# A change to a kernel

A Trainium2 kernel in Tile for eight cores. Each change is traced through the code before it is run; then its result is given, and at the end why.

## The inputs

From the reference program:

~~~python
kernel_name = 'mk_sandwich_d1_jaxref_r8_2ba04a'
~~~

The reference program's inputs, by name, type and shape, before any split over the cores:

~~~text
L0_attn_x: bfloat16 [4, 256, 512]
L0_attn_wq: bfloat16 [512, 512]
L0_attn_wk: bfloat16 [512, 128]
L0_attn_wv: bfloat16 [512, 128]
L0_attn_wo: bfloat16 [512, 512]
L0_ffn_W_base: bfloat16 [512, 512]
L0_ffn_b_base: bfloat16 [512]
L0_ffn_W_gate: bfloat16 [8, 512]
L0_ffn_A: bfloat16 [8, 16, 512]
L0_ffn_B: bfloat16 [8, 512, 16]
~~~

## The kernel

This version passes the check below.

~~~python
import numpy as np
import ml_dtypes
import concourse.bass as bass
from concourse import mybir
from concourse.libnrt import PhysicalAddress, get_dma_mask_from_physical, logical_to_physical_core_id
BF = mybir.dt.bfloat16
F32 = mybir.dt.float32
ALU = mybir.AluOpType
ACT = mybir.ActivationFunctionType
AX = mybir.AxisListType
EPS = 1e-5
NEG = -1e30
P = 128
def input_shard_spec():
    return {"L0_attn_x": (("core_a", "core_b"), None, None)}
def _rope_np():
    freqs = 1.0 / 10000.0 ** (np.arange(0, 16, 2, dtype=np.float32) / 16)
    ang = np.outer(np.arange(256, dtype=np.float32), freqs)
    return np.cos(ang), np.sin(ang)
def _tables():
    cos, sin = _rope_np()
    d = np.arange(P) % 16
    C = cos[:, d // 2].T
    S = sin[:, d // 2].T
    perm = np.zeros((P, 2, 2, P), np.float32)
    for g in range(2):
        for j in range(4):
            for u in range(2):
                for e in range(16):
                    row = 16 * (4 * g + j)
                    col = 32 * j + 16 * u + e
                    perm[row + e, g, 0, col] = 1.0
                    perm[row + (e ^ 1), g, 1, col] = -1.0 if e % 2 == 0 else 1.0
    shared = np.concatenate([C, S, perm.reshape(P, 512)], axis=1)
    sg = np.where(d % 2 == 0, -1.0, 1.0)[:, None]
    per = []
    for h in range(2):
        lo, hi = (0, 192) if h == 0 else (64, 128)
        toks = np.concatenate([np.arange(lo, lo + 64), np.arange(hi, hi + 64)])
        half = (np.arange(P) % 32) // 16
        csq = np.where(half[:, None] == 0, C[:, toks], sg * S[:, toks])
        key = np.arange(P)[:, None]
        mA = (key <= toks[None, :64]).astype(np.float32)
        mB = (key + 128 <= toks[None, 64:]).astype(np.float32)
        mq = np.where(np.arange(256)[None, :] <= toks[:, None], 0.0, NEG)
        per.append(np.concatenate([csq, mA, mB, mq], axis=1))
    bf = ml_dtypes.bfloat16
    return shared.astype(bf), np.concatenate(per, axis=0).astype(bf)
def kernel(tc, ins, outs):
    nc = tc.nc
    x, out = ins["L0_attn_x"], outs[0]
    sh_np, per_np = _tables()
    sh_d = nc.inline_tensor(sh_np, name="tab_shared")
    per_d = nc.inline_tensor(per_np, name="tab_per")
    with tc.sbuf_pool(name="w", bufs=1) as wp, tc.psum_pool(name="pp", bufs=2) as pp, \
            tc.psum_pool(name="po", bufs=1) as op_, tc.psum_pool(name="pm", bufs=2) as pm, \
            tc.manual_schedule():
        def sb(name, shape, dt=F32):
            return wp.tile(shape, dt, name=name)
        def pair():
            return pp.tile([P, 1024], F32, name="pair")
        def bank():
            return pm.tile([P, 512], F32, name="bank")
        def bankb():
            return bank()[:].bitcast(BF)
        nc.scalar.preload_act_table_set("natural_log_exp_and_others")
        xt = sb("xt", [P, 2, 512], BF)
        wq = sb("wq", [P, 4, 512], BF)
        wqs = ins["L0_attn_wq"][:, :].rearrange("(p k) n -> p k n", k=4)
        wk = sb("wk", [P, 4, 128], BF)
        wv = sb("wv", [P, 4, 128], BF)
        tab = sb("tab", [P, 1024], BF)
        ptab = sb("ptab", [P, 256], BF)
        nc.sync.dma_start(out=xt[:, 0, :], in_=x[0, 0:128, :])
        nc.scalar.dma_start(out=xt[:, 1, :], in_=x[0, 128:256, :])
        nc.sync.dma_start(out=wq[:, 0:2, :], in_=wqs[:, 0:2, :])
        nc.scalar.dma_start(out=wq[:, 2:4, :], in_=wqs[:, 2:4, :])
        nc.scalar.dma_start(out=wk[:], in_=ins["L0_attn_wk"][:, :].rearrange("(p k) n -> p k n", k=4))
        nc.scalar.dma_start(out=tab[:], in_=sh_d[:, :])
        hs = nc.sync.partition_id() % 2
        ha = nc.scalar.partition_id() % 2
        nc.sync.dma_start(out=ptab[:], in_=per_d[bass.ds(hs * 128, 128), 0:256])
        nc.sync.dma_start(out=wv[:], in_=ins["L0_attn_wv"][:, :].rearrange("(p k) n -> p k n", k=4))
        Ct, St = tab[:, 0:256], tab[:, 256:512]
        perm = tab[:, 512:1024].rearrange("p (g v c) -> p g v c", g=2, v=2)
        csq, mA, mB = ptab[:, 0:128], ptab[:, 128:192], ptab[:, 192:256]
        wo = sb("wo", [P, 4, 512], BF)
        nc.sync.dma_start(out=wo[:], in_=ins["L0_attn_wo"][:, :].rearrange("(c p) n -> p c n", p=P))
        xw = sb("xw", [P, 512], BF)
        nc.sync.dma_start(out=xw[0:64, :], in_=x[0, bass.ds(hs * 64, 64), :])
        nc.sync.dma_start(out=xw[64:128, :], in_=x[0, bass.ds(192 - hs * 64, 64), :])
        wb = sb("wb", [P, 4, 512], BF)
        nc.sync.dma_start(out=wb[:], in_=ins["L0_ffn_W_base"][:, :].rearrange("(k p) n -> p k n", p=P))
        aa = sb("aa", [P, 512], BF)
        nc.sync.dma_start(out=aa[:], in_=ins["L0_ffn_A"][:, :, :].rearrange("e r d -> (e r) d"))
        wg = sb("wg", [8, 512], BF)
        nc.sync.dma_start(out=wg[:], in_=ins["L0_ffn_W_gate"][:, :])
        bl = sb("bl", [P, 4, 8, 16], BF)
        for k in range(4):
            nc.sync.dma_start(out=bl[:, k, :, :], in_=ins["L0_ffn_B"][:, :, :].rearrange("e (k p) r -> k p e r", p=P)[k])
        bb = sb("bb", [P, 512], BF)
        nc.sync.dma_start(out=bb[:], in_=ins["L0_ffn_b_base"][:].unsqueeze(0).to_broadcast([P, 512]))
        wz = sb("wz", [P, 512], BF)
        nc.vector.memset(wz[:], 0.0)
        epst = sb("epst", [P, 1])
        nc.vector.memset(epst[:], EPS)
        ones = sb("ones", [P, 2], BF)
        nc.vector.memset(ones[:, 0:1], 1.0)
        nc.vector.memset(ones[:, 1:2], -1.0 / 512)
        ev = [sb(f"ev{r}", [P, 512], BF) for r in range(1, 8)]
        for e in ev:
            nc.vector.memset(e[:], 0.0)
        def dummies(n, m=512):
            t = bank()
            for _ in range(n):
                nc.tensor.matmul(t[:, 0:m], lhsT=wz[:, 0:128], rhs=wz[:, 0:m], start=True, stop=True)
        dummies(9)
        ident = sb("ident", [P, P], BF)
        nc.gpsimd.memset(ident[:], 0.0)
        nc.gpsimd.affine_select(out=ident[:], in_=ident[:], compare_op=ALU.not_equal, fill=1.0, base=0, pattern=[[-1, P]], channel_multiplier=1)
        tie = sb("tie", [P, 136], BF)
        nc.gpsimd.iota(tie[:, 128:136], pattern=[[-1, 8]], base=7, channel_multiplier=0, allow_small_or_imprecise_dtypes=True)
        nc.gpsimd.memset(tie[:, 0:128], 0.0)
        nc.gpsimd.tensor_scalar(out=tie[:], in0=tie[:], scalar1=2.0 ** -16, scalar2=0.0, op0=ALU.mult, op1=ALU.add)
        v1 = sb("v1", [P, 2, 8, 17], BF)
        nc.gpsimd.memset(v1[:, :, :, 16:17], 1.0)
        pB = sb("pB", [P, 4, 8, 128], BF)
        nc.gpsimd.memset(pB[:, :, :, 0:64], 0.0)
        with tc.collective(replica_groups=[list(range(8))], shared_outs=[e[:] for e in ev], sems=7) as cc:
            wqr = sb("wqr", [P, 4, 4, 8, 2, 16], BF)
            def qsrc(k):
                return wq[:, k, :].rearrange("p (a r d) -> p r a d", a=8, r=4)
            def swap(k):
                for b in range(2):
                    nc.scalar.copy(out=wqr[:, k, :, :, 1, :].rearrange("p r a (i b) -> p r a i b", b=2)[:, :, :, :, b],
                                   in_=qsrc(k).rearrange("p r a (i b) -> p r a i b", b=2)[:, :, :, :, 1 - b])
            for k in range(3):
                nc.gpsimd.tensor_copy(out=wqr[:, k, :, :, 0, :], in_=qsrc(k))
            mv1 = [sb(f"mv1{t}", [P, 2]) for t in range(2)]
            rs1 = [sb(f"rs1{t}", [P, 1]) for t in range(2)]
            xn = sb("xn", [P, 2, 512], BF)
            xv = xn[:].rearrange("p t (d k) -> p t k d", k=4)
            xnT = sb("xnT", [P, 4, 256], BF)
            xqT = sb("xqT", [P, 4, 128], BF)
            def stats(t):
                st = sb(f"st{t}", [P, 6])
                nc.vector.bn_stats(st[:], xt[:, t, :])
                nc.vector.bn_aggr(mv1[t][:], st[:])
                ln = sb(f"ln1{t}", [P, 1])
                nc.scalar.activation(out=ln[:], in_=mv1[t][:, 1:2], func=ACT.Ln, bias=epst[:], scale=1.0)
                nc.scalar.activation(out=rs1[t][:], in_=ln[:], func=ACT.Exp, scale=-0.5)
            def normx(t):
                nc.vector.tensor_scalar(out=xn[:, t, :], in0=xt[:, t, :], scalar1=mv1[t][:, 0:1], scalar2=rs1[t][:], op0=ALU.subtract, op1=ALU.mult)
            def tr(t):
                psb = bankb()[:, 0:512].rearrange("p (k n) -> p k n", k=4)
                for k in range(4):
                    nc.tensor.transpose(psb[:, k, :], xv[:, t, k, :], ident[:])
                nc.vector.tensor_copy(out=xnT[:, :, 128 * t:128 * (t + 1)], in_=psb)
                off = ha * 64 if t == 0 else 64 - ha * 64
                nc.scalar.copy(out=xqT[:, :, 64 * t:64 * t + 64], in_=psb[:, :, bass.ds(off, 64)])
            stats(0)
            swap(0)
            stats(1)
            normx(0)
            normx(1)
            swap(1)
            tr(0)
            nc.vector.tensor_copy(out=wqr[:, 3, :, :, 0, :], in_=qsrc(3))
            swap(2)
            tr(1)
            swap(3)
            kp = pair()
            for k in range(4):
                nc.tensor.matmul(kp[:, 0:256], lhsT=wk[:, k, :], rhs=xnT[:, k, :], start=(k == 0), stop=(k == 3))
            kC = sb("kC", [P, 256], BF)
            kS = sb("kS", [P, 256], BF)
            nc.vector.tensor_tensor(out=kC[:], in0=kp[:, 0:256], in1=Ct, op=ALU.mult)
            nc.vector.tensor_tensor(out=kS[:], in0=kp[:, 0:256], in1=St, op=ALU.mult)
            q32 = sb("q32", [P, 2, 4, 128], BF)
            k32 = sb("k32", [P, 2, 256], BF)
            qp = pair()
            def qproj(g):
                dst = qp[:, 512 * g:512 * g + 512].rearrange("p (r q) -> p r q", r=4)
                for r in range(4):
                    for k in range(4):
                        nc.tensor.matmul(dst[:, r, :], lhsT=wqr[:, k, r, 4 * g:4 * g + 4].rearrange("p j v d -> p (j v d)"), rhs=xqT[:, k, :], start=(k == 0), stop=(k == 3))
                nc.vector.tensor_tensor(out=q32[:, g, :, :], in0=dst, in1=csq.unsqueeze(1).to_broadcast([P, 4, 128]), op=ALU.mult)
            qproj(0)
            for g in range(2):
                o = kp[:, 512 + 256 * g:768 + 256 * g]
                nc.tensor.matmul(o, lhsT=perm[:, g, 0, :], rhs=kC[:], start=True, stop=False)
                nc.tensor.matmul(o, lhsT=perm[:, g, 1, :], rhs=kS[:], start=False, stop=True)
            nc.scalar.copy(out=k32[:], in_=kp[:, 512:1024].rearrange("p (g n) -> p g n", g=2))
            qproj(1)
            po = op_.tile([P, 1024], F32, name="po")
            pog = po[:].rearrange("p (g n) -> p g n", g=2)
            pA = sb("pA", [P, 4, 8, 128], BF)
            on = sb("on", [P, 2, 2, 128], BF)
            oT = sb("oT", [P, 4, 128], BF)
            rda = sb("rda", [P, 2, 2, 8])
            def sA(j, g, t):
                js = slice(32 * j, 32 * j + 32)
                nc.tensor.matmul(t[:, 512 * g:512 * g + 512], lhsT=k32[js, g, 0:128], rhs=q32[js, g, :, :], start=True, stop=True)
            def sB(i):
                t = pair()
                for g in range(2):
                    for jj in range(2):
                        j = 2 * i + jj
                        js = slice(32 * j, 32 * j + 32)
                        nc.tensor.matmul(t[:, 512 * jj + 256 * g:512 * jj + 256 * g + 256], lhsT=k32[js, g, 128:256], rhs=q32[js, g, :, 64:128], start=True, stop=True)
                return t
            def eA(j, t, gs=(0, 2)):
                n = gs[1] - gs[0]
                nc.scalar.activation(out=pA[:, j, 4 * gs[0]:4 * gs[1], :], in_=t[:, 512 * gs[0]:512 * gs[1]].rearrange("p (r q) -> p r q", q=128), func=ACT.Exp, scale=0.25)
                sl = pA[:, j, 4 * gs[0]:4 * gs[1], 0:64]
                nc.vector.tensor_tensor(out=sl, in0=sl, in1=mA.unsqueeze(1).to_broadcast([P, 4 * n, 64]), op=ALU.mult)
            def eB(i, t):
                dst = pB[:, 2 * i:2 * i + 2, :, 64:128].rearrange("p j h q -> p (j h) q")
                nc.scalar.activation(out=dst, in_=t[:].rearrange("p (h q) -> p h q", q=64), func=ACT.Exp, scale=0.25)
                nc.vector.tensor_tensor(out=dst, in0=dst, in1=mB.unsqueeze(1).to_broadcast([P, 16, 64]), op=ALU.mult)
            def av(j, gs=(0, 1)):
                for g in gs:
                    for r in range(4):
                        o = pog[:, g, 17 * (4 * j + r):17 * (4 * j + r) + 17]
                        nc.tensor.matmul(o, lhsT=pA[:, j, 4 * g + r, :], rhs=v1[:, 0, 4 * g + j, :], start=True, stop=False, skip_group_check=True)
                        nc.tensor.matmul(o, lhsT=pB[:, j, 4 * g + r, :], rhs=v1[:, 1, 4 * g + j, :], start=False, stop=True, skip_group_check=True)
            def flip(i):
                psb = bankb()[:, 0:256].rearrange("p (g q) -> p g q", g=2)
                for g in range(2):
                    nc.tensor.transpose(psb[:, g, :], on[:, g, i, :], ident[:])
                nc.vector.tensor_copy(out=oT[:].rearrange("p (g i) q -> p g i q", g=2)[:, :, i, :], in_=psb)
            def norm(i):
                src = pog[:, :, 136 * i:136 * i + 136].rearrange("p g (h e) -> p g h e", e=17)
                nc.vector.reciprocal(rda[:, i, :, :].unsqueeze(3), src[:, :, :, 16:17])
                nc.vector.tensor_tensor(out=on[:, :, i, :].rearrange("p g (h e) -> p g h e", e=16), in0=src[:, :, :, 0:16], in1=rda[:, i, :, :].unsqueeze(3).to_broadcast([P, 2, 8, 16]), op=ALU.mult)
                flip(i)
            wbc = sb("wbc", [P, 5, 512], BF)
            agT = sb("agT", [P, 4, 136], BF)
            wmu = sb("wmu", [P, 5])
            def wmean():
                t = bank()
                for dc in range(4):
                    for oc in range(4):
                        nc.tensor.matmul(t[:, dc:dc + 1], lhsT=wb[:, oc, 128 * dc:128 * dc + 128], rhs=ones[:, 1:2], start=(oc == 0), stop=(oc == 3))
                for k in range(4):
                    nc.tensor.matmul(t[:, 4:5], lhsT=bl[:, k, :, :].rearrange("p e r -> p (e r)"), rhs=ones[:, 1:2], start=(k == 0), stop=(k == 3))
                nc.vector.tensor_copy(out=wmu[:], in_=t[:, 0:5])
            def wT(dc):
                psb = bankb()[:, 0:512]
                for oc in range(4):
                    src = wb[:, oc, 128 * dc:128 * dc + 128] if dc < 4 else bl[:, oc, :, :].rearrange("p e r -> p (e r)")
                    nc.tensor.transpose(psb[:, 128 * oc:128 * oc + 128], src, ident[:])
                return psb
            def wTe(dc, psb, act=False):
                if act:
                    nc.scalar.activation(out=wbc[:, dc, :], in_=psb, func=ACT.Identity, bias=wmu[:, dc:dc + 1], scale=1.0)
                else:
                    nc.vector.tensor_scalar(out=wbc[:, dc, :], in0=psb, scalar1=wmu[:, dc:dc + 1], scalar2=None, op0=ALU.add)
            def agx():
                psb = bankb()[:, 0:544].rearrange("p (k n) -> p k n", k=4)
                for dc in range(4):
                    nc.tensor.transpose(psb[:, dc, 0:128], aa[:, 128 * dc:128 * dc + 128], ident[:])
                    nc.tensor.transpose(psb[:, dc, 128:136], wg[:, 128 * dc:128 * dc + 128], ident[0:8, 0:8])
                nc.vector.tensor_copy(out=agT[:], in_=psb)
            woc = sb("woc", [P, 4, 512], BF)
            wom = sb("wom", [P, 4])
            def pool_mean(dst, src, n, name):
                cur, w = src, 256
                while w >= 1:
                    nxt = sb(f"{name}{w}", [P, n, w])
                    nc.gpsimd.tensor_tensor(out=nxt[:], in0=cur[:, :, 0:w], in1=cur[:, :, w:2 * w], op=ALU.add)
                    cur, w = nxt, w // 2
                nc.gpsimd.tensor_scalar(out=dst, in0=cur[:, :, 0], scalar1=-1.0 / 512, scalar2=0.0, op0=ALU.mult, op1=ALU.add)
            pool_mean(wom[:], wo, 4, "wos")
            for c in range(4):
                nc.gpsimd.tensor_scalar(out=woc[:, c, :], in0=wo[:, c, :], scalar1=wom[:, c:c + 1], scalar2=1.0, op0=ALU.add, op1=ALU.mult)
            bsum = sb("bsum", [P, 1])
            pool_mean(bsum[:], bb[:].unsqueeze(1), 1, "bbs")
            bc = sb("bc", [P, 512], BF)
            nc.gpsimd.tensor_scalar(out=bc[:], in0=bb[:], scalar1=bsum[:], scalar2=1.0, op0=ALU.add, op1=ALU.mult)
            mvo = sb("mvo", [P, 2])
            xc = sb("xc", [P, 512])
            def own():
                sto = sb("sto", [P, 6])
                nc.vector.bn_stats(sto[:], xw[:])
                nc.vector.bn_aggr(mvo[:], sto[:])
                nc.vector.tensor_scalar(out=xc[:], in0=xw[:], scalar1=mvo[:, 0:1], scalar2=None, op0=ALU.subtract)
            t0, t1 = pair(), pair()
            sA(0, 0, t0)
            sA(0, 1, t0)
            sA(1, 0, t1)
            sA(1, 1, t1)
            vp = bank()
            for c in range(2):
                for k in range(4):
                    nc.tensor.matmul(vp[:, 128 * c:128 * c + 128], lhsT=xnT[:, k, 128 * c:128 * c + 128], rhs=wv[:, k, :], start=(k == 0), stop=(k == 3))
            eA(0, t0)
            nc.scalar.copy(out=v1[:, :, :, 0:16], in_=vp[:, 0:256].rearrange("p (c g d) -> p c g d", c=2, d=16))
            eA(1, t1)
            b0 = sB(0)
            agx()
            eB(0, b0)
            t2 = pair()
            sA(2, 0, t2)
            sA(2, 1, t2)
            own()
            eA(2, t2)
            b1 = sB(1)
            av(0)
            av(1)
            norm(0)
            eB(1, b1)
            t3 = pair()
            sA(3, 0, t3)
            sA(3, 1, t3)
            wmean()
            w0 = wT(0)
            wTe(0, w0)
            eA(3, t3, (0, 1))
            av(2)
            av(3, (0,))
            eA(3, t3, (1, 2))
            dummies(2)
            av(3, (1,))
            norm(1)
            flag = sb("flag", [1, 1], mybir.dt.int32)
            def safe_flag():
                a = sb("fl_a", [P, 32])
                src = rda[:].rearrange("p i g h -> p (i g h)")
                nc.gpsimd.tensor_scalar(out=a[:], in0=src, scalar1=2.0 ** -60, scalar2=None, op0=ALU.is_ge)
                b = sb("fl_b", [P, 32])
                nc.gpsimd.tensor_scalar(out=b[:], in0=src, scalar1=2.0 ** 60, scalar2=None, op0=ALU.is_le)
                c = sb("fl_c", [P, 32], BF)
                nc.gpsimd.tensor_tensor(out=c[:], in0=a[:], in1=b[:], op=ALU.mult)
                return c
            def sq_rstd(src, name, scale=1.0, bias=0.0):
                junk = sb(name + "_junk", [P, 512], BF)
                ss = sb(name + "_ss", [P, 1])
                nc.scalar.activation(out=junk[:], in_=src, func=ACT.Square, scale=scale, accum_out=ss[:])
                ln = sb(name + "_l", [P, 1])
                nc.scalar.activation(out=ln[:], in_=ss[:], func=ACT.Ln, bias=epst[:], scale=1.0 / 512)
                rs = sb(name + "_r", [P, 1])
                nc.scalar.activation(out=rs[:], in_=ln[:], func=ACT.Exp, scale=-0.5, bias=bias)
                return ln, rs
            mine = sb("mine", [P, 512], BF)
            def tail(tag, prep):
                big = pair()
                ps, pr = big[:, 0:512], big[:, 512:1024]
                for i, c in enumerate((0, 2, 1, 3)):
                    nc.tensor.matmul(ps, lhsT=oT[:, c, :], rhs=woc[:, c, :], start=(i == 0), stop=(i == 3))
                if prep:
                    w = [wT(1)]
                    wTe(1, w[0])
                    w.append(wT(2))
                    wTe(2, w[1])
                _, r1 = sq_rstd(ps, tag + "n1")
                u = sb(tag + "u", [P, 512], BF)
                nc.vector.scalar_tensor_tensor(out=u[:], in0=ps, scalar=r1[:], in1=xc[:], op0=ALU.mult, op1=ALU.add)
                ph = pair()
                nc.tensor.matmul(ph[:, 0:136], lhsT=ident[:], rhs=tie[:], start=True, stop=False)
                if prep:
                    w.append(wT(3))
                    wTe(3, w[2], act=True)
                ln2, r2 = sq_rstd(u[:], tag + "n2")
                s2 = sb(tag + "s2", [P, 1])
                nc.scalar.activation(out=s2[:], in_=ln2[:], func=ACT.Exp, scale=0.5)
                uT = sb(tag + "uT", [P, 4, 128], BF)
                psb = bankb()[:, 0:512]
                for k in range(4):
                    nc.tensor.transpose(psb[:, 128 * k:128 * k + 128], u[:, 128 * k:128 * k + 128], ident[:])
                nc.vector.tensor_copy(out=uT[:], in_=psb.rearrange("p (k n) -> p k n", k=4))
                x1 = sb(tag + "x1", [P, 512])
                nc.gpsimd.tensor_scalar(out=x1[:], in0=u[:], scalar1=mvo[:, 0:1], scalar2=1.0, op0=ALU.add, op1=ALU.mult)
                b2 = sb(tag + "b2", [P, 1])
                nc.gpsimd.tensor_scalar(out=b2[:], in0=ln2[:], scalar1=-0.5, scalar2=0.0, op0=ALU.mult, op1=ALU.add)
                ds = sb(tag + "ds", [P, 128], BF)
                nc.gpsimd.tensor_scalar(out=ds[:], in0=ident[:], scalar1=s2[:], scalar2=0.0, op0=ALU.mult, op1=ALU.add)
                for k in range(4):
                    nc.tensor.matmul(ph[:, 0:136], lhsT=uT[:, k, :], rhs=agT[:, k, :], start=False, stop=(k == 3))
                if prep:
                    w.append(wT(4))
                lg = ph[:, 128:136]
                m8 = sb(tag + "m8", [P, 8])
                nc.vector.max(m8[:], lg)
                nb = sb(tag + "nb", [P, 1])
                nc.vector.tensor_scalar(out=nb[:], in0=m8[:, 0:1], scalar1=r2[:], scalar2=-1.0, op0=ALU.mult, op1=ALU.mult)
                e8 = sb(tag + "e8", [P, 8])
                nc.scalar.activation(out=e8[:], in_=lg, func=ACT.Exp, scale=r2[:], bias=nb[:])
                if prep:
                    wTe(4, w[3], act=True)
                em = sb(tag + "em", [P, 8])
                es = sb(tag + "es", [P, 1])
                nc.vector.scalar_tensor_tensor(out=em[:], in0=lg, scalar=m8[:, 1:2], in1=e8[:], op0=ALU.is_ge, op1=ALU.mult, accum_out=es[:])
                nc.vector.reciprocal(es[:], es[:])
                hw = sb(tag + "hw", [P, 8, 16], BF)
                nc.vector.scalar_tensor_tensor(out=hw[:], in0=ph[:, 0:128].rearrange("p (e r) -> p e r", e=8), scalar=es[:], in1=em[:].unsqueeze(2).to_broadcast([P, 8, 16]), op0=ALU.mult, op1=ALU.mult)
                for k in range(4):
                    nc.tensor.matmul(pr, lhsT=uT[:, k, :], rhs=wbc[:, k, :], start=(k == 0), stop=False)
                nc.tensor.matmul(pr, lhsT=ds[:], rhs=bc[:], start=False, stop=False)
                psb = bankb()
                nc.tensor.transpose(psb[:, 0:128], hw[:].rearrange("p e r -> p (e r)"), ident[:])
                hT = sb(tag + "hT", [P, 128], BF)
                nc.vector.tensor_copy(out=hT[:], in_=psb[:, 0:128])
                nc.tensor.matmul(pr, lhsT=hT[:], rhs=wbc[:, 4, :], start=False, stop=True)
                if prep:
                    fc = safe_flag()
                    pf = bank()
                    nc.tensor.matmul(pf[0:1, 0:32], lhsT=ones[:, 0:1], rhs=fc[:], start=True, stop=True)
                    with nc.allow_low_precision(reason="counts up to 4096"):
                        nc.vector.tensor_reduce(out=flag[:], in_=pf[0:1, 0:32], op=ALU.add, axis=AX.X)
                _, r3 = sq_rstd(pr, tag + "n3", scale=r2[:], bias=b2[:])
                nc.vector.scalar_tensor_tensor(out=mine[:], in0=pr, scalar=r3[:], in1=x1[:], op0=ALU.mult, op1=ALU.add)
            tail("", True)
            good = nc.values_load(flag[0:1, 0:1], min_val=0, max_val=32 * P)
            with tc.If(good < 32 * P):
                mq = sb("mq", [P, 256], BF)
                nc.sync.dma_start(out=mq[:], in_=per_d[bass.ds(hs * 128, 128), 256:512])
                for i in range(2):
                    for g in range(2):
                        for h8 in range(8):
                            j, r = 2 * i + h8 // 4, h8 % 4
                            js = slice(32 * j, 32 * j + 32)
                            t = bank()
                            nc.tensor.matmul(t[:, 0:256], lhsT=q32[js, g, r, :], rhs=k32[js, g, :], start=True, stop=True)
                            sm = sb("f_sm", [P, 256])
                            nc.vector.tensor_tensor(out=sm[:], in0=t[:, 0:256], in1=mq[:], op=ALU.add)
                            mx = sb("f_mx", [P, 1])
                            nc.vector.tensor_reduce(out=mx[:], in_=sm[:], op=ALU.max, axis=AX.X)
                            nc.vector.tensor_scalar(out=mx[:], in0=mx[:], scalar1=-0.25, scalar2=None, op0=ALU.mult)
                            pq = sb("f_pq", [P, 256], BF)
                            den = sb("f_den", [P, 1])
                            nc.scalar.activation(out=pq[:], in_=sm[:], func=ACT.Exp, scale=0.25, bias=mx[:], accum_out=den[:])
                            psb = bankb()[:, 0:256]
                            for c in range(2):
                                nc.tensor.transpose(psb[:, 128 * c:128 * c + 128], pq[:, 128 * c:128 * c + 128], ident[:])
                            pT = sb("f_pT", [P, 256], BF)
                            nc.vector.tensor_copy(out=pT[:], in_=psb)
                            o = pog[:, g, 16 * h8:16 * h8 + 16]
                            for c in range(2):
                                nc.tensor.matmul(o, lhsT=pT[:, 128 * c:128 * c + 128], rhs=v1[:, c, 4 * g + j, 0:16], start=(c == 0), stop=(c == 1))
                            nc.vector.reciprocal(den[:], den[:])
                            nc.vector.tensor_scalar(out=on[:, g, i, 16 * h8:16 * h8 + 16], in0=o, scalar1=den[:], scalar2=None, op0=ALU.mult)
                    flip(i)
                tail("f_", False)
            ob = out[:, :, :].rearrange("b (c p) f -> b c p f", p=64)
            nc.sync.dma_start(out=ob[0, 0], in_=mine[0:64, :])
            nc.scalar.dma_start(out=ob[0, 3], in_=mine[64:128, :])
            for arm in tc.SwitchCoreId([mybir.EngineType.Pool], n=256):
                rank = arm.logical % 8
                phys = [logical_to_physical_core_id(arm.logical - rank + r, arm.node_id_4, trn_type="TRN2") for r in range(8)]
                masks = [get_dma_mask_from_physical(q, phys[0]) for q in phys]
                if rank:
                    pa = PhysicalAddress.from_phys(phys[0])
                    cc.remote_dma(ev[rank - 1][:], mine[:], remote_sem=cc.sems[rank - 1], pid=pa.pnc, routing_id=pa.rid, dma_engine_mask=masks[rank])
                else:
                    cc.wait_entry_barrier(synchronizes=[e[:] for e in ev])
                    for r in range(1, 8):
                        cc.wait_inc(cc.sems[r - 1], bin(masks[r]).count("1"), acquire=[ev[r - 1][:]])
        for n, r in enumerate((1, 2, 3, 4, 6, 5, 7)):
            eng = nc.sync if n % 2 == 0 else nc.scalar
            e = ev[r - 1]
            if r % 2:
                eng.dma_start(out=out[r // 2, 64:192, :], in_=e[:])
            else:
                eng.dma_start(out=ob[r // 2, 0], in_=e[0:64, :])
                eng.dma_start(out=ob[r // 2, 3], in_=e[64:128, :])
~~~

## The check

Each version is built for the chip and then run in the instruction-level simulator with its race detector on. The run must end, and the outputs must be finite and agree with the reference within bounds. A version can fail by a data race, a semaphore race, a deadlock, NaN or inf, wrong values, a read of memory that it has not written, or a refusal by the build. The simulator fills memory that was never written with NaN and refuses most reads of bytes that still belong to an earlier tile. Tile gives a tile its slot at its first write; tiles of one tag take their slots in the order in which the code first writes them, while other ready work may be reordered; a deadlock over slots is found when the kernel is built.

## Change 1, to the kernel above

~~~diff
--- before.py
+++ after.py
@@ -35,8 +35,7 @@
     sg = np.where(d % 2 == 0, -1.0, 1.0)[:, None]
     per = []
     for h in range(2):
-        lo, hi = (0, 192) if h == 0 else (64, 128)
-        toks = np.concatenate([np.arange(lo, lo + 64), np.arange(hi, hi + 64)])
+        toks = 2 * np.arange(P) + h
         half = (np.arange(P) % 32) // 16
         csq = np.where(half[:, None] == 0, C[:, toks], sg * S[:, toks])
         key = np.arange(P)[:, None]
@@ -76,19 +75,17 @@
         nc.sync.dma_start(out=wq[:, 0:2, :], in_=wqs[:, 0:2, :])
         nc.scalar.dma_start(out=wq[:, 2:4, :], in_=wqs[:, 2:4, :])
         nc.scalar.dma_start(out=wk[:], in_=ins["L0_attn_wk"][:, :].rearrange("(p k) n -> p k n", k=4))
-        nc.scalar.dma_start(out=tab[:], in_=sh_d[:, :])
         hs = nc.sync.partition_id() % 2
         ha = nc.scalar.partition_id() % 2
         nc.sync.dma_start(out=ptab[:], in_=per_d[bass.ds(hs * 128, 128), 0:256])
-        nc.sync.dma_start(out=wv[:], in_=ins["L0_attn_wv"][:, :].rearrange("(p k) n -> p k n", k=4))
-        Ct, St = tab[:, 0:256], tab[:, 256:512]
+        nc.sync.dma_start(out=tab[:], in_=sh_d[:, :])
         perm = tab[:, 512:1024].rearrange("p (g v c) -> p g v c", g=2, v=2)
         csq, mA, mB = ptab[:, 0:128], ptab[:, 128:192], ptab[:, 192:256]
         wo = sb("wo", [P, 4, 512], BF)
         nc.sync.dma_start(out=wo[:], in_=ins["L0_attn_wo"][:, :].rearrange("(c p) n -> p c n", p=P))
+        nc.sync.dma_start(out=wv[:], in_=ins["L0_attn_wv"][:, :].rearrange("(p k) n -> p k n", k=4))
         xw = sb("xw", [P, 512], BF)
-        nc.sync.dma_start(out=xw[0:64, :], in_=x[0, bass.ds(hs * 64, 64), :])
-        nc.sync.dma_start(out=xw[64:128, :], in_=x[0, bass.ds(192 - hs * 64, 64), :])
+        nc.sync.dma_start(out=xw[:], in_=x[0].rearrange("(p two) n -> p two n", two=2)[:, bass.ds(hs, 1), :])
         wb = sb("wb", [P, 4, 512], BF)
         nc.sync.dma_start(out=wb[:], in_=ins["L0_ffn_W_base"][:, :].rearrange("(k p) n -> p k n", p=P))
         aa = sb("aa", [P, 512], BF)
@@ -130,12 +127,15 @@
             wqr = sb("wqr", [P, 4, 4, 8, 2, 16], BF)
             def qsrc(k):
                 return wq[:, k, :].rearrange("p (a r d) -> p r a d", a=8, r=4)
-            def swap(k):
-                for b in range(2):
-                    nc.scalar.copy(out=wqr[:, k, :, :, 1, :].rearrange("p r a (i b) -> p r a i b", b=2)[:, :, :, :, b],
-                                   in_=qsrc(k).rearrange("p r a (i b) -> p r a i b", b=2)[:, :, :, :, 1 - b])
-            for k in range(3):
-                nc.gpsimd.tensor_copy(out=wqr[:, k, :, :, 0, :], in_=qsrc(k))
+            def plain(eng, k):
+                eng.tensor_copy(out=wqr[:, k, :, :, 0, :], in_=qsrc(k))
+            def swap(cp, k, b):
+                cp(out=wqr[:, k, :, :, 1, :].rearrange("p r a (i b) -> p r a i b", b=2)[:, :, :, :, b],
+                   in_=qsrc(k).rearrange("p r a (i b) -> p r a i b", b=2)[:, :, :, :, 1 - b])
+            plain(nc.gpsimd, 0)
+            plain(nc.gpsimd, 1)
+            sc = nc.scalar.copy
+            vc = nc.vector.tensor_copy
             mv1 = [sb(f"mv1{t}", [P, 2]) for t in range(2)]
             rs1 = [sb(f"rs1{t}", [P, 1]) for t in range(2)]
             xn = sb("xn", [P, 2, 512], BF)
@@ -156,26 +156,29 @@
                 for k in range(4):
                     nc.tensor.transpose(psb[:, k, :], xv[:, t, k, :], ident[:])
                 nc.vector.tensor_copy(out=xnT[:, :, 128 * t:128 * (t + 1)], in_=psb)
-                off = ha * 64 if t == 0 else 64 - ha * 64
-                nc.scalar.copy(out=xqT[:, :, 64 * t:64 * t + 64], in_=psb[:, :, bass.ds(off, 64)])
+                nc.scalar.copy(out=xqT[:, :, 64 * t:64 * t + 64].unsqueeze(3), in_=psb.rearrange("p k (i two) -> p k i two", two=2)[:, :, :, bass.ds(ha, 1)])
             stats(0)
-            swap(0)
+            swap(sc, 0, 0)
             stats(1)
             normx(0)
+            plain(nc.vector, 2)
             normx(1)
-            swap(1)
+            swap(sc, 0, 1)
+            swap(sc, 1, 0)
             tr(0)
-            nc.vector.tensor_copy(out=wqr[:, 3, :, :, 0, :], in_=qsrc(3))
-            swap(2)
+            plain(nc.vector, 3)
+            swap(sc, 1, 1)
             tr(1)
-            swap(3)
+            dummies(2)
+            swap(vc, 3, 0)
+            swap(vc, 3, 1)
+            swap(sc, 2, 0)
+            swap(sc, 2, 1)
             kp = pair()
             for k in range(4):
                 nc.tensor.matmul(kp[:, 0:256], lhsT=wk[:, k, :], rhs=xnT[:, k, :], start=(k == 0), stop=(k == 3))
-            kC = sb("kC", [P, 256], BF)
-            kS = sb("kS", [P, 256], BF)
-            nc.vector.tensor_tensor(out=kC[:], in0=kp[:, 0:256], in1=Ct, op=ALU.mult)
-            nc.vector.tensor_tensor(out=kS[:], in0=kp[:, 0:256], in1=St, op=ALU.mult)
+            kCS = sb("kCS", [P, 2, 256], BF)
+            nc.vector.tensor_tensor(out=kCS[:], in0=kp[:, 0:256].unsqueeze(1).to_broadcast([P, 2, 256]), in1=tab[:, 0:512].rearrange("p (v n) -> p v n", v=2), op=ALU.mult)
             q32 = sb("q32", [P, 2, 4, 128], BF)
             k32 = sb("k32", [P, 2, 256], BF)
             qp = pair()
@@ -188,9 +191,13 @@
             qproj(0)
             for g in range(2):
                 o = kp[:, 512 + 256 * g:768 + 256 * g]
-                nc.tensor.matmul(o, lhsT=perm[:, g, 0, :], rhs=kC[:], start=True, stop=False)
-                nc.tensor.matmul(o, lhsT=perm[:, g, 1, :], rhs=kS[:], start=False, stop=True)
+                nc.tensor.matmul(o, lhsT=perm[:, g, 0, :], rhs=kCS[:, 0, :], start=True, stop=False)
+                nc.tensor.matmul(o, lhsT=perm[:, g, 1, :], rhs=kCS[:, 1, :], start=False, stop=True)
             nc.scalar.copy(out=k32[:], in_=kp[:, 512:1024].rearrange("p (g n) -> p g n", g=2))
+            wom = sb("wom", [P, 4])
+            for c in (0, 2):
+                wj = sb(f"wj{c}", [P, 512], BF)
+                nc.vector.tensor_scalar(out=wj[:], in0=wo[:, c, :], scalar1=-1.0 / 512, scalar2=0.0, op0=ALU.mult, op1=ALU.add, accum_out=wom[:, c:c + 1])
             qproj(1)
             po = op_.tile([P, 1024], F32, name="po")
             pog = po[:].rearrange("p (g n) -> p g n", g=2)
@@ -198,22 +205,25 @@
             on = sb("on", [P, 2, 2, 128], BF)
             oT = sb("oT", [P, 4, 128], BF)
             rda = sb("rda", [P, 2, 2, 8])
-            def sA(j, g, t):
-                js = slice(32 * j, 32 * j + 32)
-                nc.tensor.matmul(t[:, 512 * g:512 * g + 512], lhsT=k32[js, g, 0:128], rhs=q32[js, g, :, :], start=True, stop=True)
+            def sA(i, g):
+                t = pair()
+                for jj in range(2):
+                    js = slice(64 * i + 32 * jj, 64 * i + 32 * jj + 32)
+                    nc.tensor.matmul(t[:, 512 * jj:512 * jj + 512], lhsT=k32[js, g, 0:128], rhs=q32[js, g, :, :], start=True, stop=True)
+                return t
             def sB(i):
                 t = pair()
                 for g in range(2):
                     for jj in range(2):
-                        j = 2 * i + jj
-                        js = slice(32 * j, 32 * j + 32)
+                        js = slice(64 * i + 32 * jj, 64 * i + 32 * jj + 32)
                         nc.tensor.matmul(t[:, 512 * jj + 256 * g:512 * jj + 256 * g + 256], lhsT=k32[js, g, 128:256], rhs=q32[js, g, :, 64:128], start=True, stop=True)
                 return t
-            def eA(j, t, gs=(0, 2)):
-                n = gs[1] - gs[0]
-                nc.scalar.activation(out=pA[:, j, 4 * gs[0]:4 * gs[1], :], in_=t[:, 512 * gs[0]:512 * gs[1]].rearrange("p (r q) -> p r q", q=128), func=ACT.Exp, scale=0.25)
-                sl = pA[:, j, 4 * gs[0]:4 * gs[1], 0:64]
-                nc.vector.tensor_tensor(out=sl, in0=sl, in1=mA.unsqueeze(1).to_broadcast([P, 4 * n, 64]), op=ALU.mult)
+            def eA(i, g, t, jjs=(0, 2)):
+                n = jjs[1] - jjs[0]
+                dst = pA[:, 2 * i + jjs[0]:2 * i + jjs[1], 4 * g:4 * g + 4, :]
+                nc.scalar.activation(out=dst, in_=t[:, 512 * jjs[0]:512 * jjs[1]].rearrange("p (j r q) -> p j r q", q=128, r=4), func=ACT.Exp, scale=0.25)
+                sl = dst[:, :, :, 0:64]
+                nc.vector.tensor_tensor(out=sl, in0=sl, in1=mA.unsqueeze(1).unsqueeze(1).to_broadcast([P, n, 4, 64]), op=ALU.mult)
             def eB(i, t):
                 dst = pB[:, 2 * i:2 * i + 2, :, 64:128].rearrange("p j h q -> p (j h) q")
                 nc.scalar.activation(out=dst, in_=t[:].rearrange("p (h q) -> p h q", q=64), func=ACT.Exp, scale=0.25)
@@ -224,16 +234,19 @@
                         o = pog[:, g, 17 * (4 * j + r):17 * (4 * j + r) + 17]
                         nc.tensor.matmul(o, lhsT=pA[:, j, 4 * g + r, :], rhs=v1[:, 0, 4 * g + j, :], start=True, stop=False, skip_group_check=True)
                         nc.tensor.matmul(o, lhsT=pB[:, j, 4 * g + r, :], rhs=v1[:, 1, 4 * g + j, :], start=False, stop=True, skip_group_check=True)
-            def flip(i):
+            def flip(i, gs=(0, 1)):
                 psb = bankb()[:, 0:256].rearrange("p (g q) -> p g q", g=2)
-                for g in range(2):
+                for g in gs:
                     nc.tensor.transpose(psb[:, g, :], on[:, g, i, :], ident[:])
-                nc.vector.tensor_copy(out=oT[:].rearrange("p (g i) q -> p g i q", g=2)[:, :, i, :], in_=psb)
-            def norm(i):
-                src = pog[:, :, 136 * i:136 * i + 136].rearrange("p g (h e) -> p g h e", e=17)
-                nc.vector.reciprocal(rda[:, i, :, :].unsqueeze(3), src[:, :, :, 16:17])
-                nc.vector.tensor_tensor(out=on[:, :, i, :].rearrange("p g (h e) -> p g h e", e=16), in0=src[:, :, :, 0:16], in1=rda[:, i, :, :].unsqueeze(3).to_broadcast([P, 2, 8, 16]), op=ALU.mult)
-                flip(i)
+                sl = slice(gs[0], gs[-1] + 1)
+                nc.vector.tensor_copy(out=oT[:].rearrange("p (g i) q -> p g i q", g=2)[:, sl, i, :], in_=psb[:, sl, :])
+            def norm(i, gs=(0, 1)):
+                sl, n = slice(gs[0], gs[-1] + 1), len(gs)
+                src = pog[:, sl, 136 * i:136 * i + 136].rearrange("p g (h e) -> p g h e", e=17)
+                rd = rda[:, i, sl, :].unsqueeze(3)
+                nc.vector.reciprocal(rd, src[:, :, :, 16:17])
+                nc.vector.tensor_tensor(out=on[:, sl, i, :].rearrange("p g (h e) -> p g h e", e=16), in0=src[:, :, :, 0:16], in1=rd.to_broadcast([P, n, 8, 16]), op=ALU.mult)
+                flip(i, gs)
             wbc = sb("wbc", [P, 5, 512], BF)
             agT = sb("agT", [P, 4, 136], BF)
             wmu = sb("wmu", [P, 5])
@@ -263,21 +276,20 @@
                     nc.tensor.transpose(psb[:, dc, 128:136], wg[:, 128 * dc:128 * dc + 128], ident[0:8, 0:8])
                 nc.vector.tensor_copy(out=agT[:], in_=psb)
             woc = sb("woc", [P, 4, 512], BF)
-            wom = sb("wom", [P, 4])
-            def pool_mean(dst, src, n, name):
-                cur, w = src, 256
-                while w >= 1:
-                    nxt = sb(f"{name}{w}", [P, n, w])
-                    nc.gpsimd.tensor_tensor(out=nxt[:], in0=cur[:, :, 0:w], in1=cur[:, :, w:2 * w], op=ALU.add)
-                    cur, w = nxt, w // 2
-                nc.gpsimd.tensor_scalar(out=dst, in0=cur[:, :, 0], scalar1=-1.0 / 512, scalar2=0.0, op0=ALU.mult, op1=ALU.add)
-            pool_mean(wom[:], wo, 4, "wos")
-            for c in range(4):
+            cur, w = wo[:].rearrange("p (a b) n -> p a b n", b=2)[:, :, 1, :], 256
+            while w >= 1:
+                nxt = sb(f"wos{w}", [P, 2, w])
+                nc.gpsimd.tensor_tensor(out=nxt[:], in0=cur[:, :, 0:w], in1=cur[:, :, w:2 * w], op=ALU.add)
+                cur, w = nxt, w // 2
+            nc.gpsimd.tensor_scalar(out=wom[:].rearrange("p (a b) -> p a b", b=2)[:, :, 1], in0=cur[:, :, 0], scalar1=-1.0 / 512, scalar2=0.0, op0=ALU.mult, op1=ALU.add)
+            for c in (0, 2, 1, 3):
                 nc.gpsimd.tensor_scalar(out=woc[:, c, :], in0=wo[:, c, :], scalar1=wom[:, c:c + 1], scalar2=1.0, op0=ALU.add, op1=ALU.mult)
             bsum = sb("bsum", [P, 1])
-            pool_mean(bsum[:], bb[:].unsqueeze(1), 1, "bbs")
             bc = sb("bc", [P, 512], BF)
-            nc.gpsimd.tensor_scalar(out=bc[:], in0=bb[:], scalar1=bsum[:], scalar2=1.0, op0=ALU.add, op1=ALU.mult)
+            def bias():
+                bj = sb("bj", [P, 512], BF)
+                nc.vector.tensor_scalar(out=bj[:], in0=bb[:], scalar1=-1.0 / 512, scalar2=0.0, op0=ALU.mult, op1=ALU.add, accum_out=bsum[:])
+                nc.gpsimd.tensor_scalar(out=bc[:], in0=bb[:], scalar1=bsum[:], scalar2=1.0, op0=ALU.add, op1=ALU.mult)
             mvo = sb("mvo", [P, 2])
             xc = sb("xc", [P, 512])
             def own():
@@ -285,44 +297,46 @@
                 nc.vector.bn_stats(sto[:], xw[:])
                 nc.vector.bn_aggr(mvo[:], sto[:])
                 nc.vector.tensor_scalar(out=xc[:], in0=xw[:], scalar1=mvo[:, 0:1], scalar2=None, op0=ALU.subtract)
-            t0, t1 = pair(), pair()
-            sA(0, 0, t0)
-            sA(0, 1, t0)
-            sA(1, 0, t1)
-            sA(1, 1, t1)
+            def warm(n):
+                for _ in range(n):
+                    nc.tensor.matmul(po[:, 272:512], lhsT=wz[:, 0:128], rhs=wz[:, 0:240], start=True, stop=True, skip_group_check=True)
+            a00 = sA(0, 0)
             vp = bank()
             for c in range(2):
                 for k in range(4):
                     nc.tensor.matmul(vp[:, 128 * c:128 * c + 128], lhsT=xnT[:, k, 128 * c:128 * c + 128], rhs=wv[:, k, :], start=(k == 0), stop=(k == 3))
-            eA(0, t0)
-            nc.scalar.copy(out=v1[:, :, :, 0:16], in_=vp[:, 0:256].rearrange("p (c g d) -> p c g d", c=2, d=16))
-            eA(1, t1)
+            nc.vector.tensor_copy(out=v1[:, :, :, 0:16], in_=vp[:, 0:256].rearrange("p (c g d) -> p c g d", c=2, d=16))
+            a01 = sA(0, 1)
+            eA(0, 0, a00)
             b0 = sB(0)
             agx()
+            own()
+            eA(0, 1, a01)
+            warm(4)
+            a10 = sA(1, 0)
             eB(0, b0)
-            t2 = pair()
-            sA(2, 0, t2)
-            sA(2, 1, t2)
-            own()
-            eA(2, t2)
+            wmean()
+            w0 = wT(0)
             b1 = sB(1)
+            warm(4)
             av(0)
             av(1)
+            eA(1, 0, a10)
             norm(0)
+            a11 = sA(1, 1)
             eB(1, b1)
-            t3 = pair()
-            sA(3, 0, t3)
-            sA(3, 1, t3)
-            wmean()
-            w0 = wT(0)
             wTe(0, w0)
-            eA(3, t3, (0, 1))
-            av(2)
+            warm(4)
+            av(2, (0,))
             av(3, (0,))
-            eA(3, t3, (1, 2))
-            dummies(2)
+            bias()
+            eA(1, 1, a11, (0, 1))
+            av(2, (1,))
+            eA(1, 1, a11, (1, 2))
+            norm(1, (0,))
+            warm(2)
             av(3, (1,))
-            norm(1)
+            norm(1, (1,))
             flag = sb("flag", [1, 1], mybir.dt.int32)
             def safe_flag():
                 a = sb("fl_a", [P, 32])
@@ -442,9 +456,10 @@
                             nc.vector.tensor_scalar(out=on[:, g, i, 16 * h8:16 * h8 + 16], in0=o, scalar1=den[:], scalar2=None, op0=ALU.mult)
                     flip(i)
                 tail("f_", False)
-            ob = out[:, :, :].rearrange("b (c p) f -> b c p f", p=64)
-            nc.sync.dma_start(out=ob[0, 0], in_=mine[0:64, :])
-            nc.scalar.dma_start(out=ob[0, 3], in_=mine[64:128, :])
+            ob = out[:, :, :].rearrange("b (p two) f -> b two p f", two=2)
+            def store(eng, r, src):
+                eng.dma_start(out=ob[r // 2, r % 2], in_=src[:])
+            store(nc.sync, 0, mine)
             for arm in tc.SwitchCoreId([mybir.EngineType.Pool], n=256):
                 rank = arm.logical % 8
                 phys = [logical_to_physical_core_id(arm.logical - rank + r, arm.node_id_4, trn_type="TRN2") for r in range(8)]
@@ -456,11 +471,5 @@
                     cc.wait_entry_barrier(synchronizes=[e[:] for e in ev])
                     for r in range(1, 8):
                         cc.wait_inc(cc.sems[r - 1], bin(masks[r]).count("1"), acquire=[ev[r - 1][:]])
-        for n, r in enumerate((1, 2, 3, 4, 6, 5, 7)):
-            eng = nc.sync if n % 2 == 0 else nc.scalar
-            e = ev[r - 1]
-            if r % 2:
-                eng.dma_start(out=out[r // 2, 64:192, :], in_=e[:])
-            else:
-                eng.dma_start(out=ob[r // 2, 0], in_=e[0:64, :])
-                eng.dma_start(out=ob[r // 2, 3], in_=e[64:128, :])
+        for n, r in enumerate((1, 2, 4, 3, 6, 5, 7)):
+            store(nc.scalar if n % 2 == 0 else nc.sync, r, ev[r - 1])
~~~

### Trace

1. Diff in order.
 - `toks` becomes `2 * np.arange(P) + h`; it feeds `csq`, `mA`, `mB`, `mq`.
 - The `tab` load moves to sync and `wv` moves later; `xw` becomes one strided DMA.
 - `plain` and `swap` spread the `wqr` writes over three engines.
 - The `xqT` copy takes stride 2; `dummies(2)` follows `tr(1)`.
 - `kC` and `kS` merge into `kCS`.
 - `wom` comes partly from VectorE `accum_out`, partly from a gpsimd tree; `bias()` replaces `pool_mean` for `bb`.
 - `sA`/`eA` now cover two j for one g; `flip`/`norm` take `gs`.
 - `warm` writes `po[:, 272:512]`; the attention sequence is reordered.
 - `store` writes interleaved output rows.

2. Token order. For h=0, column 0 is token 0, column 63 is 126, column 64 is 128, column 127 is 254; for h=1 each is one more. Does the 64/64 split still serve causality? Columns 0–63 hold tokens at most 127, so keys 128 and up are all masked, matching `pB[:, :, :, 0:64]` zeroed. Columns 64–127 hold tokens at least 128, so keys 0–127 are all visible and only `mA` on the first 64 is needed. `mB` compares key+128 with `toks[64:]`. `mq` uses every token. This holds.

3. `xqT`. `psb.rearrange("p k (i two) -> p k i two", two=2)[:, :, :, bass.ds(ha, 1)]` gives [128,4,64,1], equal to the unsqueezed output. For t=1, i=63, ha=1 the token is 128+127=255, landing in column 127, and `toks[127]`=255. The read is bf16 from PSUM at an offset of possibly 2 bytes. The Trainium skill's PSUM page says ScalarE may read any dtype at a multiple of its element size, so the odd start is legal.

4. `xw`. Row p of `x[0].rearrange("(p two) n -> p two n", two=2)[:, bass.ds(hs, 1), :]` is token 2p+hs, matching `toks`. Output is [128,512], input [128,1,512]: 65,536 elements each, equal once the size-1 dim is dropped. Could the builder demand equal ranks? No printed line settles this; every other DMA in the file has equal shapes. Elements and addresses agree, so a small doubt about a refusal remains.

5. `wqr` coverage. Plain half: k=0,1 on gpsimd, 2 and 3 on vector. Swapped half: (0,0),(0,1),(1,0),(1,1),(2,0),(2,1) on scalar, (3,0),(3,1) on vector. All sixteen pieces are written before `qproj(0)`. The operands are SBUF with at most three free dims, the rank `norm` also uses.

6. `kCS`. `in0` is kp bank 0 broadcast to [128,2,256]; `in1` is `tab[:, 0:512]` viewed as (v n), so v=0 is C and v=1 is S. One PSUM tensor input is legal on VectorE. The perm matmuls read `kCS[:, 0, :]` and `kCS[:, 1, :]`, so the pairing is kept.

7. `wom`. VectorE computes x·(-1/512) with a summed `accum_out` into fp32 columns 0 and 2. The gpsimd tree starts at `[:, :, 1, :]` of `(a b)`, c=1 and 3, halves 256 down to 1, and writes columns 1 and 3. All four columns precede the `woc` reads of c in (0,2,1,3). `bsum` is written by VectorE in `bias()` directly before gpsimd reads it, and `bias()` precedes `tail`. The tags `wj0`, `wj2`, `bj` and `wos{w}` do not clash. No bf16 accumulator appears, since `wom` and `bsum` are F32.

8. Scores. `sA(1,1)`: jj=0 reads partitions 64–95 into bank 0 of the pair, jj=1 reads 96–127 into bank 1. Could two row tiles hit one bank? Within `sA` each row tile has its own bank. In `sB`, jj picks the bank for both g, so again one row tile per bank. `eA` reads (j r q) with r=4, q=128 into `pA[:, 2i.., 4g:4g+4, :]`; the mask is broadcast to [128,n,4,64]. The indices agree with `av`, which reads `pA[:, j, 4g+r]`.

9. Readiness of `av`. `av(0)` and `av(1)` need `eA(0,0)`, `eA(0,1)`, `eB(0)` and `v1`; all precede. `av(2,(0,))` and `av(3,(0,))` need `eA(1,0,a10)` and `eB(1)`; they precede. `av(2,(1,))` follows `eA(1,1,a11,(0,1))`, and `av(3,(1,))` follows `(1,2)`. `norm(1,(0,))` reads g=0 columns 136–271, filled by j=2,3; `norm(1,(1,))` comes after `av(3,(1,))`. `flip(1,(1,))` writes `psb[:,1]` and copies only `psb[:, 1:2]`, so no unwritten bytes are read.

10. `warm` and PSUM bits. Group g=0 uses 16·17=272 columns, 0–271, of bank 0; `warm` uses 272–511 of the same bank. Does `start=True` spoil the sums? The PSUM page of the Trainium skill says `first_mm` clears bits, not data, over the bank. Every `av` group is a start/stop pair issued back to back, with no `warm` between, so no open sum is hit. Against VectorE: `norm(0)` reads bank 0, then `warm(4)` writes it; likewise `norm(1,(0,))` then `warm(2)`. Both touch one tile `po`, so Tile's same-bank dependency orders them, and PE also meets the flip transposes first, which wait for `on`.

11. Pair slots (2). Order: kp, qp, a00, a01, b0, a10, b1, a11, big, ph. b0 needs a00 free, `eA(0,0)` precedes; a10 needs a01, `eA(0,1)` precedes; b1 needs b0, `eB(0)` precedes; a11 needs a10, `eA(1,0)` precedes; big needs b1 and ph needs a11, both consumed. No cycle.

12. Bank slots (2). Order from `tr(0)` to `norm(1, (1,))`: tr0, tr1, dummies, vp, agx, wmean, w0, flip(0), flip(1,g0), flip(1,g1). With w0 held, flip(0) takes wmean's slot, freed by the `wmu` copy. flip(1,g0) can take flip(0)'s slot, freed by its `oT` copy, and w0 is read by `wTe(0, w0)` earlier on VectorE too. Closed. The eight banks are unchanged: 4+2+2.

13. Stores. `ob[r // 2, r % 2]` is [128,512] with row p = token 2p+r%2, matching `mine` and `ev`. r runs over 1,2,4,3,6,5,7 plus 0: eight disjoint row sets. `cc.wait_inc` with `acquire` is untouched.

14. Weighing. Values, slots, bits and orders all close. The riskiest new access is `warm` inside the `po` bank beside finished sums; it closes because `first_mm` leaves data alone and each `av` pair is complete. The remaining doubt is the size-1 dimension in the `xw` DMA. The forecast is a pass.

Verdict before the run: it passes the check (chance of passing: 83 in 100).

### Result

The version passed the check.

## Why change 1 passed

A near version read memory that it had not written, or went out of bounds:

~~~text
concourse.bass_interp.WorkerFailure: Worker process crashed during simulation: 1 (exit code 1), 2 (exit code 1), 3 (exit code 1), 4 (exit code 1), 5 (exit code 1), 6 (exit code 1), 7 (exit code 1), 8 (exit code 1)
Worker 1 raised ValueError: mine_519: access pattern [[32768, 2], [1, 32768]] at element offset 0, with 2-byte elements, spans bytes [0, 65536) of each partition, counted from the tensor's first byte there, but the tensor's bytes there are [0, 1024). On trn2 a run past the end does not wrap into the next partition: it lands on whatever is allocated after the tensor in the same one. Keep the access inside the tensor, or allocate one tensor that covers the whole range
[cut]
~~~

From that version to this one (the hunks that bear on the fault; 3 others are left out):

~~~diff
--- before.py
+++ after.py
@@ -460,10 +457,7 @@
                     flip(i)
                 tail("f_", False)
-            ob = out[:, :, :].rearrange("b (c p) f -> b c p f", p=64)
+            ob = out[:, :, :].rearrange("b (p two) f -> b two p f", two=2)
             def store(eng, r, src):
-                if r % 2:
-                    eng.dma_start(out=out[r // 2, 64:192, :], in_=src[:])
-                else:
-                    eng.dma_start(out=ob[r // 2, 0:4:3], in_=src[:].rearrange("(c p) f -> c p f", c=2))
+                eng.dma_start(out=ob[r // 2, r % 2], in_=src[:])
             store(nc.sync, 0, mine)
             for arm in tc.SwitchCoreId([mybir.EngineType.Pool], n=256):
~~~

The change could most easily have broken at the output stores, which now cover all 128 rows of `mine` in one DMA. The near version did that with `src[:].rearrange("(c p) f -> c p f", c=2)` for even `r`. This puts c outermost, so dim 0 has count 2 and steps 64·512 = 32768 elements. The remaining 64 rows become one run of 32768 2-byte elements. The message prints exactly `[[32768, 2], [1, 32768]]`: 65536 bytes in one partition, where `mine` owns 512·2 = 1024.

The deciding rule is that an SBUF-side operand takes its partitions from dim 0 alone and does not wrap at the end of a row. The message states the second half, and the skill's SBUF and DMA pages state both.

Here `in_=src[:]` keeps dim 0 as the 128 partitions of 512 elements. The regrouping sits on the DRAM side, in `"b (p two) f -> b two p f"`. That works only because `toks = 2 * np.arange(P) + h`, the `xw` load and the stride-2 `xqT` copy give every rank the alternate-token rows that its store writes, 2p + r % 2. The earlier passing kernel was protected by separate DMAs from `mine[0:64, :]` and `mine[64:128, :]`.

The trace in hindsight. The forecast was right. Step 13 comes nearest to the deciding point: it matches `ob[r // 2, r % 2]`, [128,512], to `mine`, but never states that the SBUF source must take its partitions from dim 0, the fault the near version hit. Step 2 closes the token order behind it.

Step 5 is false in "All sixteen pieces": 4 plain and 8 swapped copies make 12, and these still cover `wqr`.

The result settles step 4's doubt: the size-1 dimension in the `xw` DMA was accepted. Step 10's `warm` writes raised nothing in the simulator; a chip run of it is not run.

To carry over. When a change merges split stores of an SBUF tile into one DMA, check that the SBUF side still takes its partitions from dim 0 alone, with each run inside its partition's row, and that any regrouping of rows is done on the DRAM side and matches the token order of the tile.
